# A change to a kernel

A Trainium2 kernel in raw Bass. Each change is traced through the code before it is run; then its result is given, and at the end why.

## The inputs

The reference program's inputs, by name, type and shape:

~~~text
L0_attn_x: float32 [2, 1024, 128]
L0_attn_norm_w: float32 [128]
L0_attn_Wq: float32 [128, 128]
L0_attn_Wk: float32 [128, 128]
L0_attn_Wv: float32 [128, 128]
L0_attn_Wqf: float32 [8, 16]
L0_attn_Wkf: float32 [8, 16]
L0_attn_Wout: float32 [256, 128]
L0_ffn_Wgate: float32 [128, 8]
L0_ffn_bgate: float32 [8]
L0_ffn_W1: float32 [8, 128, 256]
L0_ffn_b1: float32 [8, 256]
L0_ffn_W2: float32 [8, 128, 256]
L0_ffn_b2: float32 [8, 256]
L0_ffn_Wg: float32 [8, 256, 256]
L0_ffn_bg: float32 [8, 256]
L0_ffn_Wl: float32 [8, 256, 256]
L0_ffn_bl: float32 [8, 256]
L0_ffn_W3: float32 [8, 256, 128]
L0_ffn_b3: float32 [8, 128]
~~~

## The kernel

This version passes the check below. Parts that the changes do not touch are left out, as marked.

~~~python
from contextlib import ExitStack
import numpy as np
import concourse.bass as bass
from concourse import mybir
ALU = mybir.AluOpType
ACT = mybir.ActivationFunctionType
AX = mybir.AxisListType
F32 = mybir.dt.float32
BF16 = mybir.dt.bfloat16
B, T, D = 2, 1024, 128
H, HD = 16, 8
WINDOW = 64
CH = 128
NC = B * T // CH
GC = 4
NG = NC // GC
GT = GC * CH
UNITS = 4
UD = HD + 1
NF = UD * (UD + 1) // 2
FS = 48
SLOTW = 288
PR = 2 * FS
# ... lines 24 to 28 left out
KR = KP + WINDOW + 2
BIG = -1.0e30
E, F = 8, 256
# ... lines 32 to 34 left out
ROW = D + 2 * E
# ... lines 36 to 39 left out
def constants():
# ... lines 41 to 70 left out
    vals = np.zeros((CH, NC, 2, 2), np.float32)
# ... lines 72 to 85 left out
def build(nc, ins, con, out):
    with ExitStack() as ctx:
        sb = lambda n, s, d=F32: ctx.enter_context(nc.sbuf_tensor(n, s, d))
        sem = lambda n: ctx.enter_context(nc.semaphore(n))
# ... lines 90 to 94 left out
        ident = sb("ident", [128, 128])
# ... lines 96 to 98 left out
        state_t = sb("state_t", [128, 2 * PR])
# ... lines 100 to 119 left out
        kv_tok = sb("kv_tok", [CH, NC, 3, D])
        rest = sb("rest", [D, 3, GT])
        w12_ = sb("w12", [D, E * 2 * F])
        wgl_ = sb("wgl", [128, E * 2 * 2 * F])
# ... lines 124 to 126 left out
        ks_ = sb("ks", [128, 2, 2, H, CH], BF16)
        qas, qs, as_, ks = qas_[0:KR], qas_[0:KR, :, 0], qas_[0:KR, :, 1], ks_[0:KR]
# ... lines 129 to 133 left out
        state = sb("state", [PR, 2, 2, CH])
# ... lines 135 to 154 left out
        vals = sb("vals", [CH, NC, 2, 2])
        before = sb("before", [128, 128], BF16)
        ones = sb("ones", [128, 128], BF16)
        count = sb("count", [128, E])
# ... lines 159 to 163 left out
        onehot = sb("onehot", [CH, 2, E])
        member = sb("member", [CH, E], BF16)
        egap = sb("egap", [CH, 1])
        wsum = sb("wsum", [CH, 1])
        parts2 = sb("parts2", [CH, 2, 2, E])
        place = sb("place", [CH, E])
        placed = sb("placed", [CH, 2, E])
        slotf = sb("slotf", [CH, 2])
        slot = sb("slot", [CH, 2, 2], mybir.dt.uint32)
        routed_row = sb("routed_row", [CH, 2, ROW])
# ... lines 174 to 183 left out
        w12 = w12_[:].rearrange("p (e f) -> p e f", e=E)
        wgl = wgl_[:].rearrange("p (e k f) -> p e k f", e=E, k=2)
        b3 = sb("b3", [128, E, D])
        w3 = sb("w3", [128, E, 2, D])
        biasT = sb("biasT", [128, E, 8])
        bcol = sb("bcol", [128, 4, 8])
        late0 = kv_tok[:].rearrange("p c w d -> p (c w d)")
        wb12 = late0[:, 0:8 * F].rearrange("p (a f) -> p a f", a=4)
        wbgl = late0[:, 8 * F:16 * F].rearrange("p (a k f) -> p a k f", a=2, k=2)
# ... lines 193 to 197 left out
        xin = sb("xin", [CH, 4, ROW])
        mweight = sb("mweight", [CH, 4])
        mrowid = sb("mrowid", [CH, 4], mybir.dt.uint32)
        res = [ks_[:].rearrange("p a w h t -> p (a w h t)").bitcast(F32)[:, 2048 * k:2048 * (k + 1)].rearrange("p (c d) -> p c d", c=NC) for k in range(2)]
# ... lines 202 to 207 stand in the diff
        still_ready = sem("still_ready")
        wstep, wstep_c = sem("wstep"), sem("wstep_c")
        mv_ready, ve_ready, pow_ready, rb_ready, h_ready = (sem(n) for n in ("mv_ready", "ve_ready", "pow_ready", "rb_ready", "h_ready"))
        hps_ready, hT_ready = sem("hps_ready"), sem("hT_ready")
        proj_ready, part0, rest1, part1, part2 = (sem(n) for n in ("proj_ready", "part0", "rest1", "part1", "part2"))
        kv_proj, kv_even, kv_odd = sem("kv_proj"), sem("kv_even"), sem("kv_odd")
        parts_out = [sem(f"parts_out{g}") for g in range(NG)]
# ... lines 215 to 218 left out
        us, ut_done, v1_ready, phik_ready, cross_ready, kv_ready, state_t_ready, state_turned, state_done, state_zeroed = (sem(n) for n in ("us", "ut_done", "v1_ready", "phik_ready", "cross_ready", "kv_ready", "state_t_ready", "state_turned", "state_done", "state_zeroed"))
        st_ready, exp_done, out_ready, evac_done = sem("st_ready"), sem("exp_done"), sem("out_ready"), sem("evac_done")
        t_out, t_cat, cat_copied, wout_ready = (sem(n) for n in ("t_out", "t_cat", "cat_copied", "wout_ready"))
        den_ready, rec_ready, att_ready = (sem(n) for n in ("den_ready", "rec_ready", "att_ready"))
        xaffine, xh_ready, x1_ready, st2_done, mv2_ready, ve2_ready, rstd2_ready, h2_ready = (
            sem(n) for n in ("xaffine", "xh_ready", "x1_ready", "st2_done", "mv2_ready", "ve2_ready", "rstd2_ready", "h2_ready"))
# ... lines 225 to 228 left out
        (r_logit, r_top, r_idx, r_idxf, r_oh, r_member, r_egap, r_ws, r_w, r_w2, r_tmp, r_row, r_place, r_placed, r_slotf, r_slot,
         r_count, pos_ready, staged, scattered) = tuple(sem(n) for n in (
             "r_logit", "r_top", "r_idx", "r_idxf", "r_oh", "r_member", "r_egap", "r_ws", "r_w", "r_w2", "r_tmp", "r_row", "r_place",
             "r_placed", "r_slotf", "r_slot", "r_count", "pos_ready", "staged")) + ([sem("scattered0"), sem("scattered1")],)
        tab, tail_ready, table_ready, padded, first_padded = sem("tab"), sem("tail_ready"), sem("table_ready"), sem("padded"), sem("first_padded")
        e_in = sem("e_in")
# ... lines 235 to 239 left out
        res_in = [sem(f"res_in{g}") for g in range(NG)]
        res_sum, out_sum = sem("res_sum"), sem("out_sum")
        BETWEEN = (((12, 128), (12, 128), (6, 512), (7, 512)), ((0, 0), (6, 128), (6, 512), (0, 0)))
        TX, X2, X1, G, L, Y = SQ, ST, A, (OUT0, OUT1), (KV, TR), PHI
        def slot32(tile, h):
            lo = 128 * (h // 4 % 2) + 32 * (h % 4)
            return tile[:, h // 8, lo:lo + 32]
        def values16(tile, lo, hi):
            return tile.rearrange("p a (r x) -> p a r x", r=2)[:, :, :, 0:128].rearrange("p a r (g f) -> p a r g f", f=32)[:, :, :, :, lo:hi]
        def folded(c):
            return c % (T // CH) != T // CH - 1, c - c // (T // CH)
        def run_steps(engine, step, places=()):
# ... lines 252 to 260 left out
            for j in range(-2, NT + 1):
                for d in places:
                    if 0 <= j + d < NT:
                        expert_of(j + d)
# ... lines 265 to 271 stand in the diff
        def part_of(g, t, part):
            if t == 1:
                return kp[:, part, bass.ds(g * GT + WINDOW, GT)]
# ... lines 275 to 280 stand in the diff
                row = engine.value_load(tail_i[0:1, e:e + 1], min_val=0, max_val=E * REGION - CH)
                engine.dma_start(routed[bass.ds(row, CH), :], padrows[:]).then_inc(padded, 16)
        block = ctx.enter_context(nc.Block())
        @block.sync
        def _(sp):
            for g in range(NG):
                sp.dma_start(x_all[:, g * GC:(g + 1) * GC], x_dram[:, g * GC:(g + 1) * GC]).then_inc(x_in[g], 16)
            for dst, src in ((wfeat[:, 0, :], ins["WqfT"]), (wfeat[:, 1, :], ins["WkfT"]), (blockdiag[:], con["blockdiag"]), (wqT[:], ins["WqT"])):
                sp.dma_start(dst, src).then_inc(f_in, 16)
            for p in range(2):
                sp.dma_start(qs[KP:KR, p], con["qrows"]).then_inc(s_in, 16)
                sp.dma_start(as_[KP:KR, p], con["arows"]).then_inc(s_in, 16)
                for w in range(2):
                    sp.dma_start(ks[KP:KR, p, w], con["krows"]).then_inc(s_in, 16)
            for dst, name in ((minus_ident, "minus_ident"), (sums, "sums"), (epslin, "epslin")):
                sp.dma_start(dst[:].rearrange("r a f -> r (a f)") if name == "sums" else dst[:], con[name]).then_inc(c_in, 16)
            def router_in():
                for dst, name in ((iota8, "iota8"), (region0, "region0"), (vals[:].rearrange("p c k w -> p (c k w)"), "vals"), (before, "before"), (ones, "ones"),
                                  (padrows, "padrows"), (tiles, "tiles"), (count, "region0")):
                    sp.dma_start(dst[:], con[name]).then_inc(r_in, 16)
                sp.dma_start(wout[:, 0, :], ins["Wout"][0:D, :]).then_inc(r_in, 16)
                sp.dma_start(wout[:, 1, :], ins["Wout"][D:2 * D, :]).then_inc(r_in, 16)
                sp.dma_start(wgate[:], ins["Wgate"]).then_inc(r_in, 16)
                sp.dma_start(bgate[:], ins["bgate"].rearrange("(a e) -> a e", a=1).to_broadcast([128, E])).then_inc(r_in, 16)
            def write_parts(g):
                sp.wait_ge(part2, 3 * (g + 1))
                for p in range(3):
                    sp.dma_start(qa_parts[p, :, :, :, g * GT:(g + 1) * GT].rearrange("d a h t -> h d a t"),
                                 qa[:, :, p, g * GT:(g + 1) * GT]).then_inc(parts_out[g], 16)
                    lo = WINDOW + g * GT if g else 0
                    sp.dma_start(k_parts[2 - p, :, :, lo:WINDOW + (g + 1) * GT].rearrange("d h t -> h d t"),
                                 kp[:, p, lo:WINDOW + (g + 1) * GT]).then_inc(parts_out[g], 16)
# ... lines 313 to 316 left out
            def load_keys(c, p, w, landed):
                for s, qp, kpp, n in RUNS:
                    lo = c * CH + w * WINDOW
                    sp.dma_start(ks[HD * s:HD * (s + n), p, w],
                                 k_parts[kpp:kpp + n, :, :, lo:lo + CH].rearrange("s d h t -> (s d) h t")).then_inc(landed, 16)
            def load_stack(c):
# ... lines 323 to 326 left out
                if p == 0:
                    sp.dma_start(ks[ROW_VALID:ROW_VALID + 1, p, 0], con["valid"][c:c + 1]).then_inc(keys0_in[p], 16)
# ... lines 329 to 335 left out
            router_in()
            write_parts(0)
            sp.wait_ge(parts_out[0], 16 * WRITES)
            sp.wait_ge(s_in, 16 * 8)
# ... lines 340 to 361 stand in the diff
            def load_tile(j, k):
                if j >= 4:
                    sp.wait_ge(tx_ready, j - 3)
                    sp.wait_ge(meta_copied, j - 3)
# ... lines 366 to 370 left out
                if j >= E:
# ... lines 372 to 374 left out
                    sp.dma_start(wb12[:, k, :], w12[:, bass.ds(e, 1), :].rearrange("p a f -> p (a f)")).then_inc(wb12_in[k], 16)
            for j in range(4):
                load_tile(j, j)
            sp.wait_ge(e_in, 16 * N_E)
# ... lines 379 to 388 left out
            for g in range(NG):
                sp.dma_start(res[0][:, g * GC:(g + 1) * GC], half_of_results(0)[:, g * GC:(g + 1) * GC]).then_inc(res_in[g], 16)
            for g in range(NG):
                sp.wait_ge(out_sum, g + 1)
                sp.dma_start(out.rearrange("b (c p) d -> p (b c) d", p=CH)[:, g * GC:(g + 1) * GC], x_all[:, g * GC:(g + 1) * GC]).then_inc(done, 16)
            sp.wait_ge(done, 16 * NG)
        @block.tensor
        def _(pe):
            mm = nc.tensor.matmul
            def keep_running(times, cols):
                for _ in range(times):
                    mm(ps[:, PHI, 0:cols], still[:, 0:128], still[:, 0:cols], start=True, stop=True)
            def weights_folded():
                pe.wait_ge(f_in, 16 * N_F)
                mm(ps[:, KV, 0:D], wfeat[:, 0, :], wfeat[:, 1, :], start=True, stop=True).then_inc(wstep, 1)
                pe.wait_ge(wstep_c, 1)
                mm(ps[:, PHI, 0:D], wqT[:], mblk[:], start=True, stop=True).then_inc(wstep, 1)
            def transposes(g):
                pe.wait_ge(h_ready, g + 1)
                if not isinstance(g, int) or g:
                    pe.wait_ge(hT_ready, g)
                for cc in range(GC):
                    t = nc.tensor.transpose(ps[:, TR, cc * CH:(cc + 1) * CH], h_tok[:, cc, :], ident[:])
                t.then_inc(hps_ready, 1)
            def group(g, last):
                pe.wait_ge(hT_ready, g + 1)
                if not g:
                    pe.wait_ge(w_in, 16 * N_W)
                for t, w in enumerate((wq[:], wkv[:, 0, :], wa[:])):
                    if not isinstance(g, int) or g:
                        pe.wait_ge(rest1, 3 * (g - 1) + t + 1)
                    if not g and t == 2:
                        weights_folded()
                        pe.wait_ge(wstep_c, 2)
                    mm(ps[:, SQ + t, :], w, hT[:, bass.ds(g * GT + WINDOW, GT)], start=True, stop=True).then_inc(proj_ready, 1)
# ... lines 424 to 432 stand in the diff
                       start=True, stop=True).then_inc(kv_proj, 1)
            pe.wait_ge(still_ready, 1)
            keep_running(18, 512)
# ... lines 436 to 438 left out
            for g in range(NG):
                group(g, g == NG - 1)
            pe.wait_ge(kv_even, NC // 2)
            pe.wait_ge(kv_odd, NC // 2)
            pe.wait_ge(rest1, 3 * NG)
# ... lines 444 to 459 stand in the diff
                        pe.wait_ge(r_logit, c - 2)
                    for k in range(2):
                        nc.tensor.transpose(ps[:, TR, k * CH:(k + 1) * CH], linT[:, 1 - p, k, :], ident[:])
                    for k in range(2):
                        t = nc.tensor.transpose(ps[:, TR, (2 + k) * CH:(3 + k) * CH], winT[:, 1 - p, k, :], ident[:])
                    t.then_inc(t_out, 1)
                if u == 1 and (has[1] or has[2]):
                    if has[1]:
                        pe.wait_ge(att_ready, c)
# ... lines 469 to 475 stand in the diff
                        for k in range(2):
                            t = nc.tensor.transpose(ps[:, TR, k * CH:(k + 1) * CH], att[:, k * H:(k + 1) * H].rearrange("p h d -> p (h d)"), ident[:])
                    if has[2]:
                        pe.wait_ge(h2_ready, c - 1)
                        t = nc.tensor.transpose(ps[:, TR, 2 * CH:3 * CH], h2[:, p, :], ident[:])
                    t.then_inc(t_cat, 1)
                if u == 2 and (has[1] or has[2]):
                    pe.wait_ge(cat_copied, c)
                    if has[3] and c - 3 < NC - 2:
                        pe.wait_ge(r_count, c - 2)
                    if has[1]:
                        mm(ps[:, TR, 384:384 + D], catT[:, 0, :], wout[:, 0, :], start=True, stop=False)
                        t = mm(ps[:, TR, 384:384 + D], catT[:, 1, :], wout[:, 1, :], start=False, stop=True)
                    if has[2]:
# ... lines 490 to 497 stand in the diff
                    pe.wait_ge(keys0_in[p], (QUARTER + 16 * (1 - p)) * (i + 1))
                    pe.wait_ge(win_in[p], QUARTER * (i + 1))
                if not isinstance(n, int) or n:
                    pe.wait_ge(max_done, n)
# ... lines 502 to 511 stand in the diff
                    pe.wait_ge(lin_in[p], QUARTER * (n // (2 * UNITS) + 1))
                    pe.wait_ge(keys1_in[p], QUARTER * (n // (2 * UNITS) + 1))
                if not isinstance(n, int) or n:
                    pe.wait_ge(square_done, n)
                for g in range(4):
                    t = mm(ps[:, A, g * CH:(g + 1) * CH], ks[:, p, 1, 4 * u + g, :], as_[:, p, 4 * u + g, :], start=True, stop=True)
                t.then_inc(a_ready, 1)
                if u % 2 == 0:
                    if n:
                        pe.wait_ge(phisq_done, n // 2)
                    for r in range(2):
                        t = mm(ps[0:PR, PHI, :], sums[:, r, :], as_[:, p, 4 * (u + r):4 * (u + r) + 4, :], start=r == 0, stop=r == 1)
                    t.then_inc(phi_ready, 1)
            def chunk(c, p, i):
                later, kf = folded(c)
                for u in range(UNITS):
# ... lines 528 to 530 left out
                        window_scores(n + 1, u + 1, p, i)
                    elif c < NC - 1:
                        window_scores(n + 1, 0, 1 - p, i + p)
                    if c and u:
# ... lines 535 to 546 stand in the diff
                        pe.wait_ge(exp_done, n)
                    for hh in range(8):
                        h = 8 * hf + hh
                        mm(ps[:, ST, hh * WINDOW:(hh + 1) * WINDOW], ks[:, p, j, h, :], qs[:, p, h, j * WINDOW:(j + 1) * WINDOW],
                           start=(hh == 0), stop=False, skip_group_check=True)
                    for hh in range(8):
                        t = mm(ps[:, ST, hh * WINDOW:(hh + 1) * WINDOW],
                               (modd if hh % 2 else mhigh)[:, u % 2, hh // 2:hh // 2 + 1].to_broadcast([128, 128]), minus_ident[:],
# ... lines 555 to 562 left out
                    bank = OUT0 + pair % 2
                    if u % 2 == 0:
# ... lines 565 to 567 left out
                        if c % (T // CH):
                            pe.wait_ge(state_done, folded(c - 1)[1] + 1)
                        elif c:
                            pe.wait_ge(state_zeroed, 1)
                        for g in range(4):
                            t = mm(ps[32 * g:32 * g + 32, bank, 0:CH], state[:, c % 2, j, 32 * g:32 * g + 32], phiq[:, pair % 2, g, :],
# ... lines 574 to 592 left out
                    for hh in range(8):
                        g, r = hh % 4, hh // 4
                        at = CH + hf * WINDOW
# ... lines 596 to 606 left out
            pe.wait_ge(x1_ready, NC)
            pe.wait_ge(r_count, NC)
            keep_running(30, 512)
            pe.wait_ge(e_in, 16 * N_E)
            def flat(ap):
                return ap.rearrange("p a f -> p (a f)")
            def step(j, k, turn, expert):
# ... lines 614 to 639 left out
                if on(2):
# ... lines 641 to 643 left out
                    nc.tensor.transpose(ps[:, TX, 0:CH], xin[:, (k + 2) % 4, 0:D], ident[:]).then_inc(tx_ready, 1)
                if on(0):
# ... lines 646 to 658 left out
                    for h in range(2):
                        for r in range(2):
                            t = mm(ps[:, L[h], 0:CH], w[:, r, F + h * 128:F + (h + 1) * 128], z[:, q, r, :],
# ... lines 662 to 665 left out
        def _(act):
            a_ = nc.scalar.activation
            act.dma_start(ident[:], con["ident"]).then_inc(i_in, 16)
            act.dma_start(norm_w[:], ins["norm_w"].rearrange("(d a) -> d a", a=1)).then_inc(n_in, 16)
            for dst, src in ((wq[:], ins["Wq"]), (wkv[:, 0, :], ins["Wk"]), (wkv[:, 1, :], ins["Wv"])):
                act.dma_start(dst, src).then_inc(w_in, 16)
            act.wait_ge(n_in, 16)
            def normed(g):
                act.wait_ge(hps_ready, g + 1)
                a_(hT[:, bass.ds(g * GT + WINDOW, GT)], ps[:, TR, :], ACT.Copy, scale=norm_w[:, 0:1]).then_inc(hT_ready, 1)
            def group(g, last):
                for t in range(3):
                    if not g and t == 2:
                        act.wait_ge(wstep, 2)
                        nc.scalar.mul(wa[:], ps[:, PHI, 0:D], 0.5).then_inc(wstep_c, 1)
                    act.wait_ge(proj_ready, 3 * g + t + 1)
                    a_(part_of(g, t, 0), ps[:, SQ + t, :], ACT.Copy, scale=float(HD) ** -0.5 if t == 0 else 1.0).then_inc(part0, 1)
                for t in range(3):
                    act.wait_ge(rest1, 3 * g + t + 1)
                    nc.scalar.copy(part_of(g, t, 1), rest[:, t, :]).then_inc(part1, 1)
                if not last:
# ... lines 687 to 693 stand in the diff
            def gap_exp(r):
                act.wait_ge(r_top, r + 1)
                a_(egap[:], top[:, 0:1], ACT.Exp, scale=-1.0, bias=top[:, 1:2]).then_inc(r_egap, 1)
            def post(c, u):
# ... lines 698 to 700 left out
                if u == 0 and has[1]:
                    if c > 1:
                        act.wait_ge(x1_ready, c - 1)
                    a_(xh[:], x_all[:, c - 1, :], ACT.Identity, scale=xscale[:, c - 1:c], bias=xbias[:, c - 1:c]).then_inc(xh_ready, 1)
                if u == 1 and (has[1] or has[2]):
                    lo, hi = (0 if has[1] else 2), (3 if has[2] else 2)
                    act.wait_ge(t_cat, c)
                    nc.scalar.copy(catT[:, lo:hi].rearrange("p k t -> p (k t)"), ps[:, TR, lo * CH:hi * CH]).then_inc(cat_copied, 1)
                if u == 3 and has[2] and c >= NC:
                    gap_exp(c - 2)
            def squares(n, u):
                act.wait_ge(a_ready, n + 1)
                if not isinstance(n, int) or n > 1:
                    act.wait_ge(out_ready, n - 1)
                a_(amat[:, u % 2].rearrange("p g t -> p (g t)"), ps[:, A, :], ACT.Square).then_inc(square_done, 1)
                if u % 2 == 0:
                    act.wait_ge(phi_ready, n // 2 + 1)
                    a_(phiq[:, n // 2 % 2].rearrange("p g t -> p (g t)"), ps[0:PR, PHI, :], ACT.Square).then_inc(phisq_done, 1)
            def chunk(c, p):
                later, kf = folded(c)
                for u in range(UNITS):
# ... lines 722 to 726 left out
                    a_(pmat[:, u % 2].rearrange("p g t -> p (g t)"), ps[:, ST, :], ACT.Exp).then_inc(exp_done, 1)
                    if later and u == 2:
                        act.wait_ge(kv_ready, 2 * kf + 2)
                        if kf:
                            act.wait_ge(state_turned, kf)
                        nc.scalar.copy(state_t[:], ps[:, KV, 0:2 * PR]).then_inc(state_t_ready, 1)
                    if later and u == 3:
# ... lines 734 to 740 stand in the diff
                        bank, a = OUT0 + pair % 2, u // 2
                        act.wait_ge(out_ready, n + 1)
                        if c > 1:
                            act.wait_ge(t_out, c - 1)
                        nc.scalar.copy(linT[:, p, a, :], ps[:, bank, 0:CH])
                        nc.scalar.copy(winT[:, p, :, a * WINDOW:(a + 1) * WINDOW],
                                       ps[:, bank, CH:2 * CH].rearrange("p (k t) -> p k t", k=2)).then_inc(evac_done, 1)
# ... lines 748 to 754 left out
            act.wait_ge(e_in, 16 * N_E)
            def step(j, k, turn, expert):
                on = lambda d: 0 <= j + d < NT
                half = lambda h: slice(h * 128, (h + 1) * 128)
# ... lines 759 to 764 left out
                if on(2):
# ... lines 766 to 768 left out
                    nc.scalar.copy(xT[:, k % 2, :], ps[:, TX, 0:CH]).then_inc(xT_copied, 1)
# ... lines 770 to 783 left out
            for g in range(NG):
                act.dma_start(res[1][:, g * GC:(g + 1) * GC], half_of_results(1)[:, g * GC:(g + 1) * GC]).then_inc(res_in[g], 16)
        @block.vector
        def _(dve):
            v = nc.vector
            v.memset(still[:], 0.0).then_inc(still_ready, 1)
            v.memset(hT[:, 0:WINDOW], 0.0).then_inc(settled, 1)
            var = mv[:, :, 1]
            def statistics(g):
                at = slice(g * GC, (g + 1) * GC)
# ... lines 794 to 802 left out
                v.tensor_scalar(vareps[:, 1, at], var[:, at], 1.0 + EPS_RMS, EPS_RMS * EPS_LN, ALU.mult, ALU.add).then_inc(ve_ready, 1)
            def residual_affine():
                dve.wait_ge(pow_ready, NG + 1)
                v.scalar_tensor_tensor(out=xbias[:], in0=mv[:, :, 0], scalar=-1.0, in1=rstd[:], op0=ALU.mult, op1=ALU.mult)
                v.tensor_scalar(xscale[:], rstd[:], 1.0, None, ALU.add).then_inc(xaffine, 1)
            def weights_masked():
                dve.wait_ge(f_in, 16 * N_F)
                dve.wait_ge(wstep, 1)
                v.tensor_tensor(mblk[:], ps[:, KV, 0:D], blockdiag[:], ALU.mult).then_inc(wstep_c, 1)
            def key_features(c, p):
                later, kf = folded(c)
                if c < 2:
                    dve.wait_ge(kv_even, (NC if c else GC) // 2)
                    dve.wait_ge(kv_odd, (NC if c else GC) // 2)
                if later:
# ... lines 818 to 820 left out
                    v.tensor_copy(u_tok[:, :, 1:UD].rearrange("p (a g r) d -> p a r g d", a=2, g=4),
                                  kv_tok[:, c, 0, :].rearrange("p (a r g d) -> p a r g d", a=2, r=2, g=4)).then_inc(us, 1)
                if later:
                    dve.wait_ge(us, kf * 2 + 1)
                    v.tensor_reduce(usum[:], u_tok[:], AX.X, ALU.add).then_inc(us, 1)
                    dve.wait_ge(us, kf * 2 + 2)
                    v.scalar_tensor_tensor(out=ut[:], in0=u_tok[:], scalar=2.0, in1=usum[:].to_broadcast([CH, H, UD]),
                                           op0=ALU.mult, op1=ALU.subtract).then_inc(ut_done, 1)
                    dve.wait_ge(ut_done, kf + 1)
                    v.tensor_tensor(phik[:, p, :, 0:UD], ut[:], u_tok[:], ALU.mult).then_inc(phik_ready, 1)
            def rows(g):
# ... lines 832 to 834 left out
                for cc in range(GC):
                    at = g * GC + cc
                    t = v.tensor_scalar(h_tok[:, cc, :], x_all[:, at, :], mv[:, at, 0:1], rboth[:, at:at + 1], ALU.subtract, ALU.mult)
                t.then_inc(h_ready, 1)
            def group(g, last):
                if not last:
                    rows(g + 1)
                for t in range(3):
# ... lines 843 to 846 left out
                        dve.wait_ge(part2, 3 * g)
                    v.scalar_tensor_tensor(out=rest[:, t, :], in0=ps[:, SQ + t, :], scalar=float(HD) ** -0.5 if t == 0 else 1.0,
                                           in1=part_of(g, t, 0), op0=ALU.mult, op1=ALU.subtract).then_inc(rest1, 1)
                dve.wait_ge(part1, 3 * g + 1)
# ... lines 851 to 857 stand in the diff
                statistics(g)
            dve.wait_ge(zeroed, 7)
            group(0, False)
            key_features(0, 0)
            for g in range(1, NG):
                group(g, g == NG - 1)
            residual_affine()
            dve.wait_ge(c_in, 16 * N_C)
            def weights_row(r):
                n, b = r + 1, r % 2
                dve.wait_ge(r_egap, n)
                v.tensor_scalar(wsum[:], egap[:], 1.0, None, ALU.add).then_inc(r_ws, 1)
                dve.wait_ge(r_ws, n)
                v.reciprocal(vals[:, r, 0, 0:1], wsum[:]).then_inc(r_w, 1)
                dve.wait_ge(r_w, n)
                v.tensor_tensor(vals[:, r, 1, 0:1], vals[:, r, 0, 0:1], egap[:], ALU.mult).then_inc(r_w2, 1)
                dve.wait_ge(r_w2, n)
                v.tensor_tensor(parts2[:], onehot[:].rearrange("p k (a e) -> p k a e", a=1).to_broadcast([CH, 2, 2, E]),
                                vals[:, r].to_broadcast([CH, 2, 2, E]), ALU.mult).then_inc(r_tmp, 1)
                dve.wait_ge(r_tmp, n)
# ... lines 878 to 889 stand in the diff
                v.tensor_reduce(slotf[:], placed[:], AX.X, ALU.add).then_inc(r_slotf, 1)
                dve.wait_ge(r_slotf, n)
                if r > 1:
                    dve.wait_ge(scattered[r % 2], 32 * (r // 2))
                v.tensor_copy(slot[:, r % 2, :], slotf[:]).then_inc(r_slot, 1)
            def post(c, u, p, i):
                if c == 1 and u == 0:
                    dve.wait_ge(r_in, 16 * N_R)
                has = [0 <= c - k < NC for k in range(4)]
                tr = ps[:, TR, :].rearrange("p (h f) -> p h f", f=16)
                z3 = zrec[:].rearrange("p (h a) -> p h a", a=1)
                if u == 0 and has[1]:
                    dve.wait_ge(t_out, c)
                    v.tensor_tensor(z3, tr[:, :, HD:UD], epslin[:].rearrange("p (h a) -> p h a", a=1), ALU.add).then_inc(den_ready, 1)
                    dve.wait_ge(den_ready, c)
                    v.reciprocal(zrec[:], zrec[:]).then_inc(rec_ready, 1)
# ... lines 906 to 908 left out
                    v.tensor_tensor(att[:], tr[:, :, 0:HD], zrec[:].to_broadcast([CH, 2 * H, HD]), ALU.mult).then_inc(att_ready, 1)
                if u == 0 and has[2]:
                    dve.wait_ge(rstd2_ready, c - 1)
                    if c > 3:
# ... lines 913 to 923 stand in the diff
                    dve.wait_ge(wout_ready, c)
                    if has[2]:
                        v.tensor_tensor(logit[:], ps[:, TR, 0:E], bgate[:], ALU.add).then_inc(r_logit, 1)
                    if has[1]:
                        dve.wait_ge(xh_ready, c)
                        v.tensor_tensor(xc, ps[:, TR, 384:384 + D], xh[:], ALU.add).then_inc(x1_ready, 1)
                    if has[2]:
                        dve.wait_ge(r_logit, n)
                        if c > 2:
                            dve.wait_ge(r_egap, n - 1)
                        v.max(top[:], logit[:]).then_inc(r_top, 1)
                    if has[1]:
                        dve.wait_ge(x1_ready, c)
# ... lines 937 to 948 left out
                    if has[1]:
                        dve.wait_ge(mv2_ready, c)
                        v.tensor_scalar(ve2[:], mv2[:, 1:2], EPS_LN, None, ALU.add).then_inc(ve2_ready, 1)
                    if has[2]:
                        dve.wait_ge(r_idxf, n)
                        if c > 2:
                            dve.wait_ge(r_placed, n - 1)
                            dve.wait_ge(r_row, n - 1)
                        v.tensor_tensor(onehot[:], iota8[:].rearrange("p (a e) -> p a e", a=1).to_broadcast([CH, 2, E]),
                                        topf[:].to_broadcast([CH, 2, E]), ALU.is_equal).then_inc(r_oh, 1)
                        dve.wait_ge(r_oh, n)
# ... lines 960 to 968 stand in the diff
                    dve.wait_ge(st_ready, n - 1)
                v.tensor_reduce(mrow[:, b], ps[:, SQ, :].rearrange("p (a k) -> p a k", k=CH), AX.X, ALU.max).then_inc(max_done, 1)
                dve.wait_ge(max_done, n + 1)
                v.tensor_copy(modd[WINDOW:, b], mhigh[WINDOW:, b]).then_inc(modd_ready, 1)
                v.tensor_tensor(modd[0:WINDOW, b], mrow[WINDOW:, b], mhigh[WINDOW:, b], ALU.subtract).then_inc(modd_ready, 1)
                dve.wait_ge(modd_ready, 2 * n + 2)
                v.tensor_tensor(mhigh[WINDOW:, b], mrow[0:WINDOW, b], mhigh[0:WINDOW, b], ALU.subtract).then_inc(mstack_ready, 1)
            def chunk(c, p, i):
                later, kf = folded(c)
# ... lines 978 to 996 left out
            dve.wait_ge(r_count, NC)
            v.scalar_tensor_tensor(out=tail_i[:], in0=region0[0:1, :], scalar=float(CH), in1=count[0:1, :],
                                   op0=ALU.add, op1=ALU.max).then_inc(tail_ready, 1)
# ... lines 1000 to 1017 left out
            dve.wait_ge(e_in, 16 * N_E)
            def flat(ap):
                return ap.rearrange("p a f -> p (a f)")
            def step(j, k, turn, expert):
                on = lambda d: 0 <= j + d < NT
                half = lambda h: slice(h * 128, (h + 1) * 128)
                if on(-1):
# ... lines 1025 to 1027 left out
                    for h in range(2):
                        dve.wait_ge(silu_done, 2 * (j - 1) + h + 1)
                        dve.wait_ge(l_ready, 2 * (j - 1) + h + 1)
                        v.scalar_tensor_tensor(out=o[:, q, h, :], in0=ps[:, L[h], 0:CH], scalar=bcol[:, m, 6 + h:7 + h], in1=sg[:, q, h, :],
                                               op0=ALU.add, op1=ALU.mult).then_inc(o_ready, 1)
# ... lines 1033 to 1063 left out
            for g in range(NG):
                at = slice(g * GC, (g + 1) * GC)
# ... lines 1066 to 1070 left out
        def _(pool):
# ... lines 1072 to 1074 left out
            q.memset(kp[:, :, 0:WINDOW], 0.0).then_inc(zeroed, 1)
            pool.wait_ge(zeroed, 3)
            q.memset(values16(v1[:].rearrange("p k w a x -> p (k w a) x"), HD, UD), 1.0).then_inc(zeroed, 1)
            for g in range(NG):
                at = slice(g * GC, (g + 1) * GC)
                pool.wait_ge(ve_ready, g + 1)
                q.tensor_tensor(rboth[:, at], vareps[:, 1, at], minus_half[:, at], ALU.pow).then_inc(pow_ready, 1)
                if g == 0:
                    q.memset(state[:], 0.0).then_inc(zeroed, 1)
                    q.memset(phik[:], 0.0).then_inc(zeroed, 1)
                    q.memset(u_tok[:, :, 0:1], 1.0).then_inc(zeroed, 1)
            for g in range(NG):
# ... lines 1087 to 1089 left out
                if g == 0:
                    q.tensor_scalar(vareps[:, 0, :], mv[:, :, 1], EPS_LN, None, ALU.add).then_inc(rb_ready, 1)
                    pool.wait_ge(rb_ready, 1)
                    q.tensor_tensor(rstd[:], vareps[:, 0, :], minus_half[:], ALU.pow).then_inc(pow_ready, 1)
            def cross_products(c, p, part):
                if part == 0:
                    pool.wait_ge(us, folded(c)[1] * 2 + 1)
                at = UD
# ... lines 1098 to 1104 left out
            def values(c, p):
                if c > 1:
                    pool.wait_ge(out_ready, UNITS * (c - 1))
                if c < 2:
                    pool.wait_ge(kv_even, (NC if c else GC) // 2)
                    pool.wait_ge(kv_odd, (NC if c else GC) // 2)
                for w in range(2):
                    t = q.tensor_copy(values16(v1[:, p, w], 0, HD), kv_tok[:, c, 2 - w, :].rearrange("p (a r g d) -> p a r g d", a=2, r=2, g=4))
                t.then_inc(v1_ready, 1)
            def scatter(b, k):
                q.indirect_dma_start(routed, bass.IndirectOffsetOnAxis(slot[:, b, k:k + 1], 0), routed_row[:, b, :], None).then_inc(scattered[b], 16)
            def stage(r):
                if r > 1:
                    pool.wait_ge(scattered[r % 2], 32 * (r // 2))
                pool.wait_ge(h2_ready, r + 1)
                q.tensor_copy(routed_row[:, r % 2, 0:D], h2[:, r % 2, :]).then_inc(staged, 1)
            def scatter_first(r):
                pool.wait_ge(r_slot, r + 1)
                pool.wait_ge(r_row, r + 1)
# ... lines 1124 to 1126 left out
                scatter(r % 2, 0)
            def post(c, u, p, i):
                has = [0 <= c - k < NC for k in range(4)]
                if u == 0 and 0 <= c - 4 < NC - 3:
                    scatter(p, 1)
                if u == 1 and has[3] and c - 3 < NC - 2:
                    stage(c - 3)
                if u == 3 and has[1]:
                    pool.wait_ge(ve2_ready, c)
# ... lines 1136 to 1143 stand in the diff
                    scatter(p, 1)
            def chunk(c, p, i):
                for u in range(UNITS):
                    n = c * UNITS + u
# ... lines 1148 to 1150 left out
                    if u >= 2 and c < NC - 1 and folded(c + 1)[0]:
# ... lines 1152 to 1154 left out
                    if u == 0 and c == T // CH - 1:
                        pool.wait_ge(inter_done, 2 * c)
                        q.memset(state[:, (c + 1) % 2], 0.0).then_inc(state_zeroed, 1)
# ... lines 1158 to 1168 left out
            pool.wait_ge(e_in, 16 * N_E)
            pool.wait_ge(v1_ready, NC)
            def step(j, k, turn, expert):
                if E <= j + 1 < NT:
                    if j + 1 >= E + 2:
                        pool.wait_ge(l_ready, 2 * j)
                    q.tensor_copy(wbgl[:, (k + 1) % 2].rearrange("p k f -> p (k f)"),
                                  wgl[:, bass.ds(expert(1), 1)].rearrange("p a k f -> p (a k f)")).then_inc(wbgl_ready, 1)
# ... lines 1177 to 1184 left out
def kernel(**inputs):
# ... lines 1186 to 1196 left out
    feed, ins, cin = {}, {}, {}
# ... lines 1198 to 1205 left out
~~~

## The check

Each version is built for the chip and then run in the instruction-level simulator with its race detector on. The run must end, and the outputs must be finite and agree with the reference within bounds. A version can fail by a data race, a semaphore race, a deadlock, NaN or inf, wrong values, a read of memory that it has not written, or a refusal by the build. The simulator fills memory that was never written with NaN and refuses most reads of bytes that still belong to an earlier tile.

## Change 1, to the kernel above

~~~diff
--- before.py
+++ after.py
@@ -202,6 +202,7 @@
         ps = ctx.enter_context(nc.psum_tensor("ps", [128, 8, 512], F32))
         still = sb("still", [128, 512], BF16)
         SQ, ST, A, OUT0, OUT1, PHI, KV, TR = range(8)
+        KV_BANKS = (OUT0, OUT1, PHI, KV)
         i_in, n_in, w_in, f_in, c_in, r_in, s_in = (sem(n) for n in ("i_in", "n_in", "w_in", "f_in", "c_in", "r_in", "s_in"))
         x_in = [sem(f"x_in{g}") for g in range(NG)]
         zeroed = sem("zeroed")
@@ -265,7 +266,7 @@
                 step(j, j % 4, lambda d: (j + d) // 4, lambda d: expert_of(j + d))
                 known.pop(j - 3, None)
         x_dram = ins["x"].rearrange("b (c p) d -> p (b c) d", p=CH)
-        N_W, N_F, N_C, N_R, N_E = 3, 4, 3, 12, 10
+        N_W, N_F, N_C, N_R, N_E = 3, 4, 3, 12, 18
         WRITES = 6
         QUARTER = 16 * len(RUNS)
         split = lambda n: ins[n].rearrange("(a e) f -> a e f", a=1).to_broadcast([128, E, ins[n].shape[1]])
@@ -275,6 +276,8 @@
             return qa[:, t // 2, part, bass.ds(g * GT, GT)]
         def half_of_results(k):
             return results[k * N:(k + 1) * N, :].rearrange("(p c) d -> p c d", p=CH)
+        def positions_of(r):
+            return ps[:, TR if r < NC - 2 else ST, 384:384 + 2 * E]
         def pad_regions(engine):
             engine.wait_ge(tail_ready, 1)
             for e in range(E):
@@ -340,22 +343,25 @@
             load_stack(0)
             write_parts(1)
             load_stack(1)
-            for g in range(2, NG):
-                write_parts(g)
             sp.wait_ge(r_in, 16 * N_R)
             sp.dma_start(routed[0:E * REGION, :].rearrange("(e r) w -> r e w", e=E)[0:CH],
                          padrows[:].rearrange("p (a w) -> p a w", a=1).to_broadcast([CH, E, ROW])).then_inc(first_padded, 16)
-            for g in range(1, NG):
-                sp.wait_ge(parts_out[g], 16 * WRITES)
-            pieces = [(w12[:, :, 0:F], ins["W1"].rearrange("e d f -> d e f"), e_in), (w12[:, :, F:], ins["W2"].rearrange("e d f -> d e f"), e_in)] + [
-                (wgl[:, :, k, lo:lo + F], ins[n][:, k * 128:(k + 1) * 128, :].rearrange("e d f -> d e f"), e_in)
-                for k in range(2) for lo, n in ((0, "Wg"), (F, "Wl"))] + [
-                (w3[:, :, k, :], ins["W3"][:, k * 128:(k + 1) * 128, :].rearrange("e d f -> d e f"), e_in) for k in range(2)] + [
-                (b3[:], split("b3"), e_in), (biasT[:], ins["biasT"].rearrange("p (e c) -> p e c", e=E), e_in)]
+            halves = (slice(0, E // 2), slice(E // 2, E))
+            pieces = [(w12[:, h, lo:lo + F], ins[n][h].rearrange("e d f -> d e f")) for lo, n in ((0, "W1"), (F, "W2")) for h in halves] + [
+                (wgl[:, h, k, lo:lo + F], ins[n][h, k * 128:(k + 1) * 128, :].rearrange("e d f -> d e f"))
+                for k in range(2) for lo, n in ((0, "Wg"), (F, "Wl")) for h in halves] + [
+                (w3[:, h, k, :], ins["W3"][h, k * 128:(k + 1) * 128, :].rearrange("e d f -> d e f")) for k in range(2) for h in halves] + [
+                (b3[:], split("b3")), (biasT[:], ins["biasT"].rearrange("p (e c) -> p e c", e=E))]
+            first = NC - len(pieces) // 2 - 1
             for c in range(2, NC):
+                if c == GC:
+                    for g in range(1, NG):
+                        sp.wait_ge(parts_out[g], 16 * WRITES)
                 load_stack(c)
-                for dst, src, got in pieces[c - 3:c - 2] if c >= 3 else ():
-                    sp.dma_start(dst, src).then_inc(got, 16)
+                if c < GC:
+                    write_parts(c)
+                for dst, src in pieces[2 * (c - first):2 * (c - first) + 2] if c >= first else ():
+                    sp.dma_start(dst, src).then_inc(e_in, 16)
             sp.dma_start(routed[E * REGION:E * REGION + CH, :], padrows[:]).then_inc(padded, 16)
             for p in range(2):
                 sp.wait_ge(scattered[p], 16 * NC)
@@ -424,9 +430,9 @@
                 if not last:
                     transposes(g + 1)
                 for cc in range(GC):
-                    bank, lo = OUT0 + cc % 2, g * GT + cc * CH
-                    if not isinstance(g, int) or g or cc > 1:
-                        pe.wait_ge((kv_even, kv_odd)[cc % 2], (GC * g + cc) // 2)
+                    bank, lo = KV_BANKS[cc], g * GT + cc * CH
+                    if g:
+                        pe.wait_ge((kv_even, kv_odd)[cc % 2], (GC * (g - 1) + cc) // 2 + 1)
                     mm(ps[:, bank, 0:2 * D], hT[:, lo + WINDOW:lo + WINDOW + CH], wkv[:].rearrange("p a d -> p (a d)"),
                        start=True, stop=True)
                     mm(ps[:, bank, 2 * D:3 * D], hT[:, lo:lo + CH], wkv[:, 1, :],
@@ -444,16 +450,15 @@
             pe.wait_ge(c_in, 16 * N_C)
             def positions(r):
                 pe.wait_ge(r_member, r + 1)
-                mm(ps[:, TR, 384:384 + E], before[:], member[:], start=True, stop=True)
-                mm(ps[:, TR, 392:392 + E], ones[:], member[:], start=True, stop=True).then_inc(pos_ready, 1)
+                at = positions_of(r)
+                mm(at[:, 0:E], before[:], member[:], start=True, stop=True)
+                mm(at[:, E:2 * E], ones[:], member[:], start=True, stop=True).then_inc(pos_ready, 1)
             def post(c, u, p):
                 has = [0 <= c - k < NC for k in range(4)]
                 if c == 1 and u == 0:
                     pe.wait_ge(r_in, 16 * N_R)
                 if u == 0 and has[1]:
                     pe.wait_ge(evac_done, 2 * c)
-                    if c < NC and folded(c - 1)[0]:
-                        pe.wait_ge(state_done, folded(c - 1)[1] + 1)
                     if c > 1:
                         pe.wait_ge(x1_ready, c - 1)
                     if c > 2:
@@ -469,7 +474,6 @@
                     else:
                         pe.wait_ge(x1_ready, NC)
                         pe.wait_ge(r_logit, c - 2)
-                        pe.wait_ge(r_count, c - 2)
                     if has[3] and c - 3 < NC - 2:
                         positions(c - 3)
                     if has[1]:
@@ -490,8 +494,8 @@
                         t = mm(ps[:, TR, 0:E], catT[:, 2, :], wgate[:], start=True, stop=True)
                     t.then_inc(wout_ready, 1)
                 if u == 3 and has[2] and c >= NC:
-                    if has[1]:
-                        pe.wait_ge(x1_ready, c)
+                    if c > NC:
+                        pe.wait_ge(r_count, c - 2)
                     positions(c - 2)
             def window_scores(n, u, p, i):
                 if u == 0:
@@ -502,10 +506,9 @@
                 j, hf = u // 2, u % 2
                 for hh in range(8):
                     h = 8 * hf + hh
-                    for z in range(0, WINDOW, 32):
-                        r, at = WINDOW * (hh % 2) + z, j * WINDOW + z
-                        t = mm(ps[r:r + 32, SQ, (hh // 2) * CH:(hh // 2 + 1) * CH], qs[:, p, h, at:at + 32], ks[:, p, j, h, :],
-                               start=True, stop=True)
+                    r = WINDOW * (hh % 2)
+                    t = mm(ps[r:r + WINDOW, SQ, (hh // 2) * CH:(hh // 2 + 1) * CH], qs[:, p, h, j * WINDOW:(j + 1) * WINDOW],
+                           ks[:, p, j, h, :], start=True, stop=True)
                 t.then_inc(sq_ready, 1)
             def linear_scores(n, u, p):
                 if u == 0:
@@ -535,12 +538,8 @@
                         post(c, u, p)
                     if later and u == 3:
                         pe.wait_ge(state_t_ready, kf + 1)
-                        if c:
-                            pe.wait_ge(x1_ready, c)
-                        if c > 1:
-                            pe.wait_ge(r_logit, c - 1)
                         for a in range(2):
-                            t = nc.tensor.transpose(ps[0:PR, TR, a * CH:(a + 1) * CH], state_t[:, a * PR:(a + 1) * PR], ident[:])
+                            t = nc.tensor.transpose(ps[0:PR, OUT0, (2 + a) * CH:(3 + a) * CH], state_t[:, a * PR:(a + 1) * PR], ident[:])
                         t.then_inc(state_turned, 1)
                     pe.wait_ge(mstack_ready, n + 1)
                     if n:
@@ -687,7 +686,7 @@
                     normed(g + 1)
                 for cc in range(0, GC, 2):
                     act.wait_ge(kv_proj, g * GC + cc + 1)
-                    nc.scalar.copy(kv_tok[:, g * GC + cc].rearrange("p w d -> p (w d)"), ps[:, OUT0, 0:3 * D]).then_inc(kv_even, 1)
+                    nc.scalar.copy(kv_tok[:, g * GC + cc].rearrange("p w d -> p (w d)"), ps[:, KV_BANKS[cc], 0:3 * D]).then_inc(kv_even, 1)
             normed(0)
             for g in range(NG):
                 group(g, g == NG - 1)
@@ -734,7 +733,7 @@
                         act.wait_ge(state_turned, kf + 1)
                         if c:
                             act.wait_ge(inter_done, 2 * c)
-                        nc.scalar.copy(state[:, (c + 1) % 2].rearrange("p a x -> p (a x)"), ps[0:PR, TR, 0:2 * CH]).then_inc(state_done, 1)
+                        nc.scalar.copy(state[:, (c + 1) % 2].rearrange("p a x -> p (a x)"), ps[0:PR, OUT0, 2 * CH:4 * CH]).then_inc(state_done, 1)
                     if c < NC - 1 or u < 3:
                         squares(n + 1, (u + 1) % 4)
                     if u % 2:
@@ -851,7 +850,7 @@
                 v.tensor_tensor(part_of(g, 0, 2), rest[:, 0, :], part_of(g, 0, 1), ALU.subtract).then_inc(part2, 1)
                 for cc in range(1, GC, 2):
                     dve.wait_ge(kv_proj, g * GC + cc + 1)
-                    v.tensor_copy(kv_tok[:, g * GC + cc].rearrange("p w d -> p (w d)"), ps[:, OUT1, 0:3 * D]).then_inc(kv_odd, 1)
+                    v.tensor_copy(kv_tok[:, g * GC + cc].rearrange("p w d -> p (w d)"), ps[:, KV_BANKS[cc], 0:3 * D]).then_inc(kv_odd, 1)
             statistics(0)
             rows(0)
             for g in range(1, NG):
@@ -878,12 +877,36 @@
                 if r > 1:
                     dve.wait_ge(scattered[b], 32 * (r // 2))
                 v.tensor_tensor(routed_row[:, b, D:].rearrange("p (w e) -> p w e", w=2), parts2[:, 0], parts2[:, 1], ALU.add).then_inc(r_row, 1)
+            def places_and_row(r):
+                n, b = r + 1, r % 2
+                dve.wait_ge(pos_ready, n)
+                v.tensor_tensor(place[:], positions_of(r)[:, 0:E], count[:], ALU.add).then_inc(r_place, 1)
+                dve.wait_ge(r_egap, n)
+                v.tensor_scalar(wsum[:], egap[:], 1.0, None, ALU.add).then_inc(r_ws, 1)
+                dve.wait_ge(r_place, n)
+                v.tensor_tensor(placed[:], onehot[:], place[:].rearrange("p (a e) -> p a e", a=1).to_broadcast([CH, 2, E]),
+                                ALU.mult).then_inc(r_placed, 1)
+                dve.wait_ge(r_ws, n)
+                v.reciprocal(vals[:, r, 0, 0:1], wsum[:]).then_inc(r_w, 1)
+                dve.wait_ge(r_placed, n)
+                v.tensor_reduce(slotf[:], placed[:], AX.X, ALU.add).then_inc(r_slotf, 1)
+                dve.wait_ge(r_w, n)
+                v.tensor_tensor(vals[:, r, 1, 0:1], vals[:, r, 0, 0:1], egap[:], ALU.mult).then_inc(r_w2, 1)
+                dve.wait_ge(r_slotf, n)
+                dve.wait_ge(scattered[b], 32 * (r // 2))
+                v.tensor_copy(slot[:, b, :], slotf[:]).then_inc(r_slot, 1)
+                dve.wait_ge(r_w2, n)
+                v.tensor_tensor(parts2[:], onehot[:].rearrange("p k (a e) -> p k a e", a=1).to_broadcast([CH, 2, 2, E]),
+                                vals[:, r].to_broadcast([CH, 2, 2, E]), ALU.mult).then_inc(r_tmp, 1)
+                v.tensor_tensor(count[:], positions_of(r)[:, E:2 * E], count[:], ALU.add).then_inc(r_count, 1)
+                dve.wait_ge(r_tmp, n)
+                v.tensor_tensor(routed_row[:, b, D:].rearrange("p (w e) -> p w e", w=2), parts2[:, 0], parts2[:, 1], ALU.add).then_inc(r_row, 1)
             def places(r):
                 n = r + 1
                 dve.wait_ge(pos_ready, n)
-                v.tensor_tensor(place[:], ps[:, TR, 384:384 + E], count[:], ALU.add).then_inc(r_place, 1)
+                v.tensor_tensor(place[:], positions_of(r)[:, 0:E], count[:], ALU.add).then_inc(r_place, 1)
                 dve.wait_ge(r_place, n)
-                v.tensor_tensor(count[:], ps[:, TR, 392:392 + E], count[:], ALU.add).then_inc(r_count, 1)
+                v.tensor_tensor(count[:], positions_of(r)[:, E:2 * E], count[:], ALU.add).then_inc(r_count, 1)
                 v.tensor_tensor(placed[:], onehot[:], place[:].rearrange("p (a e) -> p a e", a=1).to_broadcast([CH, 2, E]),
                                 ALU.mult).then_inc(r_placed, 1)
                 dve.wait_ge(r_placed, n)
@@ -913,11 +936,16 @@
                         dve.wait_ge(staged, c - 3)
                     v.tensor_scalar(h2[:, p, :], x_all[:, c - 2, :], mv2[:, 0:1], rstd2[:, 0:1],
                                     ALU.subtract, ALU.mult).then_inc(h2_ready, 1)
-                if u == 0 and has[3] and c - 3 < NC - 2:
+                if u == 0 and has[3] and c < NC:
                     weights_row(c - 3)
+                if u == 0 and c == NC + 1:
+                    places_and_row(c - 3)
                 if u == 1 and has[3] and c - 3 < NC - 2:
-                    dve.wait_ge(cat_copied, c)
+                    if c < NC:
+                        dve.wait_ge(cat_copied, c)
                     places(c - 3)
+                    if c == NC:
+                        weights_row(c - 3)
                 if u == 2 and (has[1] or has[2]):
                     n = c - 1
                     xc = x_all[:, c - 1, :] if has[1] else None
@@ -960,9 +988,8 @@
                         if c > 2:
                             dve.wait_ge(pos_ready, n - 1)
                         v.tensor_tensor(member[:], onehot[:, 0], onehot[:, 1], ALU.add).then_inc(r_member, 1)
-                if u == 3 and has[2] and c >= NC:
-                    places(c - 2)
-                    weights_row(c - 2)
+                if u == 3 and c == NC + 1:
+                    places_and_row(c - 2)
             def maxima(n, b):
                 dve.wait_ge(sq_ready, n + 1)
                 if n > 1:
@@ -1136,8 +1163,8 @@
                     q.tensor_tensor(rstd2[:], ve2[:], minus_half[:, 0:1], ALU.pow).then_inc(rstd2_ready, 1)
                 if u == (2 if c == NC else 3) and has[3] and c - 3 < NC - 2:
                     scatter_first(c - 3)
-                    if c == NC:
-                        scatter(1 - p, 1)
+                if u == 3 and c == NC:
+                    scatter(1 - p, 1)
                 if u == 3 and has[2] and c >= NC:
                     stage(c - 2)
                     scatter_first(c - 2)
~~~

### Trace

1. Hunks, in order.
- `KV_BANKS = (OUT0, OUT1, PHI, KV)`: banks 3, 4, 5, 6.
- `N_E` goes from 10 to 18.
- `positions_of(r)`: TR for r < 14, ST for r = 14, 15, columns 384:400.
- SP: `write_parts(2)` and `(3)` move after `load_stack(2)` and `(3)`; the `parts_out` waits move to c == 4; weights are split into halves.
- PE kv projections: new banks, new waits.
- `positions` uses `positions_of`; waits on `state_done`, `r_count` and `x1_ready` go.
- `window_scores`: 64-row outputs.
- State transposes: OUT0 columns 256:512 instead of TR; two waits removed.
- ACT and DVE kv copies and the state copy follow the banks.
- DVE: `places_and_row`; the `cat_copied` wait only for c < NC; `weights_row(13)` moves after `places(13)`.
- Pool: `scatter(1 - p, 1)` moves to u == 3 at c == NC.

2. Constants: NC = 16, NG = 4, GT = 512. Pieces: W1/W2 4, Wg/Wl 8, W3 4, b3 and biasT 2, total 18. `first = 16 - 9 - 1 = 6`: c = 6 takes 0:2, c = 14 takes 16:18, c = 15 takes none. That gives 18 increments, matching `16 * N_E`. Shapes: `w12[:, h, lo:lo + F]` is [128, 4, 256] and its source after the rearrange is the same; wgl and w3 match likewise.

3. Do `load_stack(2)` and `(3)` read parts not yet landed? Key reads are `k_parts[..., lo:lo + CH]`, lo = c*128 + w*64. For c = 3, w = 1 that is 448:576. Group 0 wrote 0:576, and `sp.wait_ge(parts_out[0], 16 * WRITES)` stands before. Queries for c = 3 would be tokens 384:512, also group 0, though the body of `load_stack` is left out. c = 4 follows the waits for groups 1 to 3. The weight pieces start at c = 6, later still, so any reuse of the parts' storage keeps its wait. No printed work of chunks 0 and 1 needs groups 2 or 3 in DRAM, so no cycle shows.

4. Kv banks. In group 0, PHI and KV hold the folded weights. Their readers are `v.tensor_tensor(mblk...)` and `nc.scalar.mul(wa[:], ps[:, PHI, 0:D]...)`, both counted by `wstep_c`; PE waits for 2 before the third projection, ahead of the kv matmuls. For g = 1 the waits are even 1, odd 1, even 2, odd 2; for g = 3, even 5, odd 5, even 6, odd 6. Each is exactly the previous group's copy of that bank. After the loop PE waits for 8 and 8. Ordered.

5. Window scores: `ps[r:r + WINDOW, ...]` with r = 0 or 64 and 64 stationary columns. The starts 0 and 64 are allowed tile starts, each matmul is start and stop, and columns and values match the two old 32-row pieces.

6. State in OUT0. At u = 3 the pair is odd, so the chunk's own output is in OUT1. OUT0 was last read by ACT's evacuation at u = 1. ACT then issues the `state_t` copy at u = 2, whose `state_t_ready` PE awaits; the Trainium skill makes ACT's queue strict FIFO. OUT0 is next written at chunk c + 1, u = 0, after `pe.wait_ge(state_done, folded(c - 1)[1] + 1)`. At c = 8 chunk 7 made no transpose. No accumulation group of OUT0 is open at u = 3, so cleared bits harm nothing. The removed `x1_ready` and `r_logit` waits protected TR, which that transpose no longer touches.

7. ST positions. At c = 16, u = 3, `positions(14)` writes ST; the last exp was consumed by the output matmuls of n = 63. `positions(15)` at c = 17 waits `r_count` 15, which follows both reads for r = 14. Separate storage and order hold.

8. Router tail on DVE. c = 16: u = 1 `places(13)` then `weights_row(13)`; c = 17: u = 0 `places_and_row(14)`, u = 3 `places_and_row(15)`. Every r appears once. `egap` is read by row 13 before `v.max` for r = 14 raises `r_top`, so `gap_exp(14)` cannot overwrite early. The onehot write for r = 14 waits `r_placed` and `r_row` 14, both raised in u = 1. For r = 15, `scattered[1]` must reach 224, i.e. 14 scatters; row 13's second goes out at c = 16, u = 3. Pool's `scatter_first(14)` waits on DVE's c = 17, u = 0 work, which needs `rstd2_ready` 16 and `staged` 14, both earlier on Pool. No cycle.

9. The dropped `cat_copied` wait at c = 16, u = 1. PE's order, fully printed in the diff: `positions(13)` into TR 384:400, raising `pos_ready` to 14; then two transposes of `att` into TR 0:256; then `pe.wait_ge(h2_ready, c - 1)` and the h2 transpose into TR 256:384, raising `t_cat`. ACT then copies `ps[:, TR, lo * CH:hi * CH]`.
DVE's order: att, `h2_ready` 15 at u = 0, then `places(13)`: `dve.wait_ge(pos_ready, n)` with n = 14, then it reads `ps[:, TR, 384:392]`, then 392:400. Since r = 13 < 14, `positions_of` gives TR, not ST.

10. Is there any other order between DVE's TR reads and PE's transposes? The matmul that raises `pos_ready` to 14 is issued before the transposes, so that count does not cover them. PE's next wait on DVE counts is `r_count` 14 at u = 2, after the transposes. The h2 transpose is released by `h2_ready` 15, which DVE raises immediately before `places(13)`; nothing in `places` waits for `t_cat` or `cat_copied`. So the PE writes of TR and the DVE reads of TR are unordered on all 128 partitions, and so are ACT's catT copy and DVE's reads. For c = 3..15 the kept `dve.wait_ge(cat_copied, c)` orders both pairs.

11. Bytes are disjoint: columns 0:384 against 384:400. The Trainium skill says PSUM must be guarded by bank and quadrant, and that two engines in one bank and quadrant collide even at disjoint columns, reads against reads included. This pair therefore conflicts. It is also close in time, as `h2_ready` releases both sides together.

12. The removed `r_count` wait at c = 17, u = 1: DVE's last TR position reads were r = 13, covered by `r_count` 14 at c = 16, u = 2; r = 14 reads ST. That one closes.

13. Weighing: banks, counts, shapes, scatters and the moved DMAs hold up. The open place is c = 16, u = 1, where DVE reads TR with only `pos_ready` behind it while PE and then ACT use the same bank. The expected first failure is a PSUM bank conflict reported as a data race. The remaining doubt is whether the detector reports disjoint columns of one bank.

Verdict before the run: it fails with a data race (chance of passing: 14 in 100).

### Result

The version failed with a data race.

~~~text
PsumBankConflict: PSUM bank conflict (core 0): DVE READ(ps) and the earlier PE WRITE(ps) both use PSUM bank 7, partitions 0-31, and nothing orders them: the earlier instruction is PE instruction #3283 and engine DVE is only synchronized with PE instructions through #3280.
Prior Instruction I-5710 :  PE Matmult wait:S[h2_ready]>=15 out=[dt.float32@ps_set+3840:[[4096, 128], [1, 128]]] in=[dt.float32@ident_set:[[128, 128], [1, 128]], dt.float32@h2_set:[[256, 128], [1, 128]]] start_tensor_calc=True stop_tensor_calc=True is_transpose=True tile_size=(128, 128) tile_position=(0, 0)  update:S[t_cat]++1
Current Instruction I-10837 : DVE TensorTensor wait:S[pos_ready]>=14 out=[dt.float32@place_set:[[8, 128], [1, 8]]] in=[dt.float32@ps_set+3968:[[4096, 128], [1, 8]], dt.float32@count_set:[[8, 128], [1, 8]]] op=AluOpType.add  update:S[r_place]++1
~~~

## Trying a fix

Steps 9 to 11 found this: the DVE read of ps for place, after pos_ready 14, and PE's h2 transpose, after h2_ready 15, meet unordered in bank 7. The `if c < NC:` skips cat_copied 16; restoring that wait orders both PE's transposes and ACT's catT copy.

~~~diff
--- before.py
+++ after.py
@@ -942,6 +942,5 @@
                     places_and_row(c - 3)
                 if u == 1 and has[3] and c - 3 < NC - 2:
-                    if c < NC:
-                        dve.wait_ge(cat_copied, c)
+                    dve.wait_ge(cat_copied, c)
                     places(c - 3)
                     if c == NC:
~~~

At c = 16, cat_copied 16 follows ACT's catT read, which follows t_cat and all transposes, so places(13) meets a quiet TR bank. PE's next TR write waits r_count 14. No cycle arises: t_cat needs att_ready 16 and h2_ready 15, both raised by DVE before this wait. The count exists, as the original loop used it. What remains is a second fault in left-out lines or in the rearranged tail and state bank. Chance of passing: 88 in 100.

The patched version passed the check.

The run confirms that the restored wait at c = 16 clears the reported conflict and that the build ends with correct values; the patched version was not run on a chip. It cures the fault, since both earlier users of TR now finish before `places(13)` reads. It gives up the overlap of `places(13)`, and of the DVE work queued behind it, with the transposes and the catT copy. The other hunks passed together, none tested alone.

## Why change 1 failed

The deciding rule is the one on the Trainium skill's PSUM page: two engines in one bank and quadrant collide even at disjoint columns, so an order is needed although no byte is shared. Before the change, `dve.wait_ge(cat_copied, c)` stood without a condition and gave that order at c = 16 too. The page gives error 1004 and corrupted reads, so a chip is exposed whenever the accesses overlap.

The trace in hindsight. The verdict was right, and steps 9 to 11 decided it. Recounting the kv waits (1, 1, 2, 2 and 5, 5, 6, 6), the 18 loads, 224 = 14 scatters and the key range 448:576 confirms those numbers. One sentence of step 10 is false as written: after `pos_ready` 14, PE's next wait on a DVE count is `h2_ready` 15, before the h2 transpose, and not `r_count` 14 at u = 2. The step's next sentence brings in that wait, and DVE raises it before its TR read, so it does not order that read and the conclusion stands. Step 11 says that `h2_ready` releases both sides together, which is also false: it releases only PE, while DVE, which raises it, goes on to `places(13)` with only `pos_ready` 14 to wait for. Step 9 also says that PE's order is fully printed in the diff; the transposes and `t_cat` are printed in the kernel listing. The result settles the doubt in step 13: the detector does report disjoint columns of one bank. Step 3's query range rested on the left-out body of `load_stack`, and step 6's pair parity partly on left-out lines. The ACT copy against DVE's read, named in step 10, is a second pair that the message does not name; the patched version orders it as well, since `cat_copied` is raised by that copy.

To carry over. When a cross-engine wait is dropped for the last trips of a pipeline, check for each such trip which PSUM bank the reader really uses, and compare accesses by bank and quadrant, not by columns.
